# A change to a kernel

A Trainium2 kernel in raw Bass. Each change is traced through the code before it is run; then its result is given, and at the end why.

## The inputs

From the reference program:

~~~python
kernel_name = 'mk_gnn_ffn_d1_gnn_r32_b0f516'
~~~

The reference program's inputs, by name, type and shape:

~~~text
x: float32 [3125, 256]
src: int32 [53125]
dst: int32 [53125]
L0_gnn_Wq: float32 [256, 256]
L0_gnn_bq: float32 [256]
L0_gnn_Wk: float32 [256, 256]
L0_gnn_bk: float32 [256]
L0_gnn_Wv: float32 [256, 256]
L0_gnn_bv: float32 [256]
L0_gnn_Wskip: float32 [256, 256]
L0_gnn_bskip: float32 [256]
L0_gnn_ln1_g: float32 [256]
L0_gnn_ln1_b: float32 [256]
L0_gnn_W1: float32 [256, 1024]
L0_gnn_b1: float32 [1024]
L0_gnn_W2: float32 [1024, 256]
L0_gnn_b2: float32 [256]
L0_gnn_ln2_g: float32 [256]
L0_gnn_ln2_b: float32 [256]
L0_ffn_Wr: float32 [256, 8]
L0_ffn_br: float32 [8]
L0_ffn_W1: float32 [8, 256, 256]
L0_ffn_b1: float32 [8, 256]
L0_ffn_g1: float32 [8, 256]
L0_ffn_be1: float32 [8, 256]
L0_ffn_m1: float32 [8, 256]
L0_ffn_v1: float32 [8, 256]
L0_ffn_W2: float32 [8, 256, 256]
L0_ffn_b2: float32 [8, 256]
L0_ffn_g2: float32 [8, 256]
L0_ffn_be2: float32 [8, 256]
L0_ffn_m2: float32 [8, 256]
L0_ffn_v2: float32 [8, 256]
L0_ffn_Wo: float32 [8, 256, 256]
L0_ffn_bo: float32 [8, 256]
~~~

## The kernel

This version passes the check below. Parts that the changes do not touch are left out, as marked.

~~~python
from contextlib import ExitStack
import concourse.bass as bass
from concourse import mybir
F32 = mybir.dt.float32
BF16 = mybir.dt.bfloat16
F32R = mybir.dt.float32r
I32 = mybir.dt.int32
ALU = mybir.AluOpType
ACT = mybir.ActivationFunctionType
AX = mybir.AxisListType
P = 128
N, HID, E = 3125, 256, 53125
H, D = 4, 64
FF = 4 * HID
NB, BP = 25, 125
KC = HID // P
# ... lines 17 to 19 left out
TG, TP = 2, TILES // 2
# ... lines 21 to 23 left out
SG, SP_ = 2, STEPS // 2
# ... lines 25 to 28 left out
HW_ = D + 1
HALFW = H * HW_
# ... lines 31 to 36 left out
NQ, NA, NO = 4, 2, 4
GU = 5
G = NB // GU
# ... lines 40 to 42 left out
NE = 8
GNP = GN + 1
HALVES_P = [(0, 314), (314, GNP)]
NP = 2 * NE
# ... lines 47 to 51 left out
def project(nc, ctx, io, keep):
    c = ExitStack()
    with c:
# ... lines 55 to 58 left out
        def sem(name):
            return ctx.enter_context(nc.semaphore(name))
        xs = sb("xs", [BP, NB, HID])
        wqk = sb("wqk", [P, KC, 2 * HID])
        wvs = sb("wvs", [P, KC, 2 * HID])
# ... lines 64 to 71 left out
        xnT = sb("xnT", [P, 2, KC, BP])
# ... lines 73 to 85 left out
        before = sb("before", [TP, TG, NB])
# ... lines 87 to 106 left out
        psT = [pb(f"psT{b}", [P, 512]) for b in range(2)]
# ... lines 108 to 117 left out
        s_q, s_rest, s_row, s_pad = sem("s_q"), sem("s_rest"), sem("s_row"), sem("s_pad")
# ... lines 119 to 167 left out
        def _(pool):
# ... lines 169 to 176 left out
            nc.gpsimd.memset(mh[:, :], -0.5).then_inc(s_pad, 1)
            nc.gpsimd.memset(kvst[:, :, :], 0.0).then_inc(s_pad, 1)
            pool.wait_ge(s_pad, 1)
# ... lines 180 to 189 left out
            def split(t, b, first_use):
                pool.wait_ge(s_qh, t + 1)
                nc.gpsimd.tensor_tensor(r32[:, b, :], q32[:, b, :], q3[:, 0, bass.ds(t, 1), :].rearrange("p a d -> p (a d)"),
                                        ALU.subtract).then_inc(s_r1, 1)
                pool.wait_ge(s_qm, t + 1)
                nc.gpsimd.tensor_tensor(q3[:, 2, bass.ds(t, 1), :].rearrange("p a d -> p (a d)"), r32[:, b, :],
                                        q3[:, 1, bass.ds(t, 1), :].rearrange("p a d -> p (a d)"),
                                        ALU.subtract).then_inc(s_ql, 1)
            with pool.Fori(0, NB - 1, 2) as t:
                split(t, 0, False)
                split(t + 1, 1, False)
            split(NB - 1, 0, False)
        @block.scalar
        def _(act):
            def part(t, b):
                act.wait_ge(s_tr, t + 1)
                nc.scalar.activation(xnT[:, b, :, :], psT[b][:, 0:KC * BP].rearrange("p (k n) -> p k n", k=KC),
                                     ACT.Copy).then_inc(s_xt, 1)
            def high(t, b):
                act.wait_ge(s_q, t + 1)
                nc.scalar.activation(q3[:, 0, bass.ds(t, 1), :].rearrange("p a d -> p (a d)"), q32[:, b, :],
                                     ACT.Copy).then_inc(s_qh, 1)
            def middle(t, b):
                act.wait_ge(s_r1, t + 1)
                nc.scalar.activation(q3[:, 1, bass.ds(t, 1), :].rearrange("p a d -> p (a d)"), r32[:, b, :],
                                     ACT.Copy).then_inc(s_qm, 1)
            part(0, 0)
            with act.Fori(0, NB - 1, 2) as t:
                part(t + 1, 1)
                high(t, 0)
                middle(t, 0)
                part(t + 2, 0)
                high(t + 1, 1)
                middle(t + 1, 1)
            high(NB - 1, 0)
            middle(NB - 1, 0)
        @block.tensor
        def _(pe):
            pe.wait_ge(s_const, 4)
            pe.wait_ge(s_tab, 7)
            for g in range(TG):
                last = nc.tensor.matmul(psX[0][0:NB, 0:1], before[:, g, :], ones[0:TP, 0:1], start=(g == 0), stop=(g == TG - 1))
            last.then_inc(s_tabpe, 1)
# ... lines 233 to 237 left out
            def rows(t, b):
                pe.wait_ge(s_xn, t + 1)
                for k in range(KC):
                    last = nc.tensor.transpose(psT[b][:, k * BP:(k + 1) * BP], xn[:, b, k * P:(k + 1) * P],
                                               ident[0:BP, 0:BP])
                last.then_inc(s_tr, 1)
            def products(t, b, fresh):
# ... lines 245 to 247 left out
                for w, ps in ((wqk, psW[b][0]), (wvs, psW[b][1])):
                    for k in range(KC):
                        last = nc.tensor.matmul(ps[0:BP, :], xnT[:, b, k, :], w[:, k, :], start=(k == 0), stop=(k == KC - 1))
                last.then_inc(s_pr, 1)
# ... lines 252 to 264 left out
            for k, ps in ((0, psW[0][0]), (1, psW[0][1]), (2, psW[1][0])):
                for l in range(LT):
                    for g in range(SG):
                        a = drel[:, g, l * P:(l + 1) * P] if k == 1 else grec[:, g, k * TL + l * P:k * TL + (l + 1) * P]
                        at = l * STEPS + g * SP_
                        nc.tensor.transpose(ps[:, at:at + SP_], a, ident[0:SP_, 0:SP_])
            for k, ps in ((0, psT[0]), (1, psT[1]), (2, psW[1][1])):
                for l in range(LT):
                    for g in range(SG):
                        at = l * STEPS + g * SP_
                        last = nc.tensor.matmul(ps[0:1, at:at + SP_], mins[:, k, l, g:g + 1], ident[0:SP_, 0:SP_],
                                                start=True, stop=True)
            last.then_inc(s_tabpe, 1)
        @block.vector
        def _(dve):
# ... lines 280 to 319 left out
            dve.wait_ge(s_pad, 2)
# ... lines 321 to 373 left out
            def as_made(ps, n):
                return ps[0:n, 0:LT * STEPS].rearrange("p (l s) -> p l s", l=LT)
# ... lines 376 to 381 left out
            nc.vector.tensor_copy(by_step(pbrow[:, :]), as_made(psT[1], 1)).then_inc(s_tab, 1)
# ... lines 383 to 386 left out
            for h in range(H):
                for l in range(LT):
                    nc.vector.tensor_copy(keep["fwd"][:, :, h, 1 + l:W + 1:LT],
                                          psT[0][0:1, l * STEPS:(l + 1) * STEPS].rearrange("p (c j) -> p c j", c=C))
# ... lines 391 to 397 left out
def attend(nc, ctx, io, keep):
    c = ExitStack()
    with c:
# ... lines 401 to 404 left out
        def sem(name):
            return ctx.enter_context(nc.semaphore(name))
# ... lines 407 to 462 left out
        def live(i, j, fresh, lag=0):
# ... lines 464 to 517 left out
        def _(act):
            def at(i, j, fresh):
                m = CR * i + j // CP - 1
                jj = j % CP
                if staged(i, j, fresh):
                    if jj == 0:
                        act.wait_ge(s_mp, NT * m + T_IN)
                        nc.scalar.activation(nrow[:, 0:P], psM[0:R, P:2 * P], ACT.Copy).then_inc(s_nrow, 1)
                    if jj == 6:
                        act.wait_ge(s_mv, NV * m + V_FMIN)
                        nc.scalar.activation(fx[:, :], fm[:, :], ACT.Exp, scale=SCALE).then_inc(s_fx, 1)
                        act.wait_ge(s_mv, NV * m + V_DIFF)
                        out = ring[:, :, (j // CP - 1) % CR, :].rearrange("p w (h e) -> p h w e", h=H)[:, :, :, D]
                        nc.scalar.activation(out, dif[:, :, :], ACT.Exp, scale=SCALE).then_inc(s_exp, 1)
                if live(i, j, fresh, PV_LAG):
# ... lines 533 to 535 left out
                    for k in range(LT):
                        for h in range(H):
                            row = ring[:, LT * (sj % CP) + k, sj // CP, h * HW_:(h + 1) * HW_]
                            last = nc.scalar.activation(row[:, 0:D], row[:, 0:D], ACT.Copy, scale=row[:, D:HW_])
                    last.then_inc(s_pv, 1)
            walk(act, at)
        @block.tensor
        def _(pe):
            pe.wait_ge(s_set, 5)
            def expand(i, j, fresh):
# ... lines 546 to 551 left out
                for k in range(LT):
                    w = LT * jj + k
                    for part in range(3):
                        last = nc.tensor.matmul(psQ[j % NQ][:, k * HID:(k + 1) * HID], ohT[par][:, w * P:(w + 1) * P],
                                                q3[:, part, bass.ds(blk, 1), :].rearrange("p a d -> p (a d)"),
                                                start=(part == 0), stop=(part == 2))
                last.then_inc(s_qe, 1)
            def rest(i, j, fresh):
# ... lines 560 to 562 left out
                if live(i, j, fresh, SUM_LAG):
# ... lines 564 to 569 left out
                    for k in range(LT):
                        last = nc.tensor.matmul(psA[sj % NA][0:BP, 0:HALFW], oh[:, sj % NO, k, :],
                                                ring[:, LT * (sj % CP) + k, sj // CP, :], start=(k == 0), stop=(k == LT - 1))
                    last.then_inc(s_agg, 1)
# ... lines 574 to 755 left out
def mlp(nc, ctx, io, keep):
    c = ExitStack()
    with c:
# ... lines 759 to 762 left out
        def sem(name):
            return ctx.enter_context(nc.semaphore(name))
# ... lines 765 to 767 left out
        w1 = sb("w1", [P, KC, FF])
# ... lines 769 to 783 left out
        hT = sb("hT", [P, KC, GN])
# ... lines 785 to 799 left out
        psT = [pb(f"psT2{b}", [P, 512]) for b in range(2)]
        psF = [pb(f"psF{b}", [P, 512]) for b in range(3)]
# ... lines 802 to 820 left out
        def _(sp):
            def group(g, fresh):
                if not fresh:
                    sp.wait_ge(s_resu, g)
                sp.dma_start(res[:, :, :], res_v[:, bass.ds(g, 1), :, :].rearrange("p g u d -> p (g u) d")).then_inc(s_res, 16)
                if not fresh:
                    sp.wait_ge(s_xinu, g)
                sp.dma_start(xin[:, :, :], x_v[:, bass.ds(g, 1), :, :].rearrange("p g u d -> p (g u) d")).then_inc(s_xin, 16)
            group(0, True)
            for k, a in enumerate(("v1", "v2")):
# ... lines 831 to 836 left out
            for k, a in enumerate(("b1", "g1", "be1", "m1", "b2", "g2", "be2", "m2")):
# ... lines 838 to 846 left out
            with sp.Fori(1, G) as g:
                group(g, False)
                store(g - 1)
            store(G - 1)
            sp.wait_ge(s_x1o, 16 * G)
        @block.gpsimd
        def _(pool):
# ... lines 854 to 860 left out
            def root(g, k, m, s_m, s_v, s_r, out=None):
# ... lines 862 to 865 left out
                nc.gpsimd.tensor_tensor(rs[:, k, :] if out is None else out, ve[:, k, :], mh[:, :], ALU.pow).then_inc(s_r, 1)
# ... lines 867 to 869 left out
            with pool.Fori(0, G - 1) as g:
# ... lines 871 to 873 left out
            root(G - 1, 1, mv2, s_mv2, s_ve2, s_rs2)
            root3(G - 1)
        @block.scalar
        def _(act):
            def columns(g):
                for u in range(GU):
                    act.wait_ge(s_tr, GU * g + u + 1)
                    nc.scalar.activation(hT[:, :, u * BP:(u + 1) * BP],
                                         psT[u % 2][:, 0:KC * BP].rearrange("p (k n) -> p k n", k=KC), ACT.Copy).then_inc(s_hT, 1)
            def gelu(g, fresh):
                if not fresh:
                    act.wait_ge(s_fo, GU * g)
                for n, (m, (a, b)) in enumerate((m, ab) for m in range(FC) for ab in HALVES):
                    act.wait_ge(s_ff, 2 * FC * g + n + 1)
                    nc.scalar.activation(gT[:, m, a:b], psF[n % 3][:, 0:b - a], ACT.Gelu, bias=b1c[:, m:m + 1]).then_inc(s_ge, 1)
            columns(0)
            act.wait_ge(s_bc, 1)
            gelu(0, True)
            with act.Fori(1, G) as g:
                columns(g)
                gelu(g, False)
        @block.tensor
        def _(pe):
            def columns(g, fresh):
                pe.wait_ge(s_h, g + 1)
                for u in range(GU):
                    if not (fresh and u < 2):
                        pe.wait_ge(s_hT, GU * g + max(u - 1, 0))
                    for k in range(KC):
                        last = nc.tensor.transpose(psT[u % 2][:, k * BP:(k + 1) * BP], h[:, u, k * P:(k + 1) * P],
                                                   ident[0:BP, 0:BP])
                    last.then_inc(s_tr, 1)
            def first(g, fresh):
                pe.wait_ge(s_hT, GU * g + GU)
                for n, (m, (a, b)) in enumerate((m, ab) for m in range(FC) for ab in HALVES):
                    if not (fresh and n < 3):
                        pe.wait_ge(s_ge, 2 * FC * g + n - 2)
                    for k in range(KC):
                        last = nc.tensor.matmul(psF[n % 3][:, 0:b - a], w1[:, k, m * P:(m + 1) * P], hT[:, k, a:b],
                                                start=(k == 0), stop=(k == KC - 1))
                    last.then_inc(s_ff, 1)
            def second(g, fresh):
                pe.wait_ge(s_ge, 2 * FC * g + 2 * FC)
                for u in range(GU):
                    if not (fresh and u < 2):
                        pe.wait_ge(s_y, GU * g + max(u - 1, 0))
                    for m in range(FC):
                        last = nc.tensor.matmul(psO[u % 2][0:BP, 0:HID], gT[:, m, u * BP:(u + 1) * BP], w2[:, m, :],
                                                start=(m == 0), stop=(m == FC - 1))
                    last.then_inc(s_fo, 1)
            pe.wait_ge(s_row, 96)
            nc.tensor.transpose(psB[:, 0:FC], b1r[:, :], ident[0:FC, 0:FC]).then_inc(s_bt, 1)
            columns(0, True)
# ... lines 927 to 931 left out
            for k in range(4):
                last = nc.tensor.transpose(psB[:, 64 + k * NP:64 + (k + 1) * NP], sc[:, k, :], ident[0:NP, 0:NP])
            last.then_inc(s_scp, 1)
            columns(1, False)
            second(0, True)
            with pe.Fori(1, G - 1) as g:
                first(g, False)
                columns(g + 1, False)
                second(g, False)
            first(G - 1, False)
            second(G - 1, False)
        @block.vector
        def _(dve):
# ... lines 945 to 955 left out
            def norm1(g, fresh):
# ... lines 957 to 973 left out
                for u in range(GU):
                    last = nc.vector.tensor_scalar(y[:, u, :], y[:, u, :], mv[:, u, 0:1], rs[:, 0, u:u + 1],
                                                   ALU.subtract, ALU.mult)
                last.then_inc(s_ln1, 1)
# ... lines 978 to 985 left out
            def norm2(g):
# ... lines 987 to 994 left out
                dve.wait_ge(s_ln2, K2 * g + GU)
                held(dve, s_turn[1])
                for u in range(GU):
                    nc.vector.bn_aggr(mv2[:, u, :], st2[:, u, :]).then_inc(s_mv2, 1)
                dve.wait_ge(s_rs2, g + 1)
                for u in range(GU):
                    last = nc.vector.tensor_scalar(z[:, u, :], z[:, u, :], mv2[:, u, 0:1], rs[:, 1, u:u + 1],
                                                   ALU.subtract, ALU.mult)
                last.then_inc(s_ln2, 1)
                dve.wait_ge(s_ln2, K2 * g + GU + 1)
                nc.vector.tensor_tensor(z[:, :, :], z[:, :, :], rows(g2b), ALU.mult).then_inc(s_ln2, 1)
                dve.wait_ge(s_ln2, K2 * g + GU + 2)
                nc.vector.tensor_tensor(z[:, :, :], z[:, :, :], rows(be2), ALU.add).then_inc(s_ln2, 1)
                dve.wait_ge(s_ln2, K2 * g + GU + 3)
                dve.wait_ge(s_xin, 16 * g + 16)
                nc.vector.tensor_tensor(x1[:, bass.ds(GU * g, GU), :], z[:, :, :], xin[:, :, :], ALU.add).then_inc(s_xinu, 1)
                dve.wait_ge(s_xinu, g + 1)
                held(dve, s_turn[1])
                for u in range(GU):
                    nc.vector.bn_stats(st2[:, u, :], x1[:, bass.ds(GU * g + u, 1), :].rearrange("p t d -> p (t d)")).then_inc(s_st3, 1)
                dve.wait_ge(s_st3, GU * g + GU)
                held(dve, s_turn[1])
                for u in range(GU):
                    nc.vector.bn_aggr(mvs[:, u, :], st2[:, u, :]).then_inc(s_mvs, 1)
                dve.wait_ge(s_mvs, GU * g + GU)
                nc.vector.tensor_copy(mv3[:, bass.ds(GU * g, GU), :], mvs[:, :, :]).then_inc(s_mv3, 1)
            norm1(0, True)
            dve.wait_ge(s_prm, 128)
            dve.wait_ge(s_hvl, 16)
            for l in range(2):
                nc.vector.tensor_tensor(sc[:, 2 * l, :], prm[:, 4 * l + 1, :], hv[:, l, :], ALU.mult).then_inc(s_sc, 1)
                nc.vector.tensor_tensor(tmp[:, l, :], prm[:, 4 * l, :], prm[:, 4 * l + 3, :], ALU.subtract).then_inc(s_sc, 1)
            dve.wait_ge(s_sc, 4)
            for l in range(2):
                nc.vector.tensor_tensor(tmp[:, l, :], tmp[:, l, :], sc[:, 2 * l, :], ALU.mult).then_inc(s_tm, 1)
            dve.wait_ge(s_tm, 2)
            for l in range(2):
                nc.vector.tensor_tensor(sc[:, 2 * l + 1, :], tmp[:, l, :], prm[:, 4 * l + 2, :], ALU.add).then_inc(s_sc, 1)
            dve.wait_ge(s_scp, 1)
            nc.vector.tensor_copy(keep["scT"][:, :, :], psB[:, 64:64 + 4 * NP].rearrange("p (k n) -> p k n", k=4)).then_inc(s_scT, 1)
            with dve.Fori(0, G - 1) as g:
                norm1(g + 1, False)
                norm2(g)
            norm2(G - 1)
def experts(nc, ctx, io, keep):
    c = ExitStack()
    with c:
        def sb(name, shape, dt=F32):
            return c.enter_context(nc.sbuf_tensor(name, shape, dt))
        def pb(name, shape):
            return c.enter_context(nc.psum_tensor(name, shape, F32))
        def sem(name):
            return ctx.enter_context(nc.semaphore(name))
        ident, mv3, rs3, scT = keep["ident"], keep["mv3"], keep["rs3"], keep["scT"]
        wh = [sb(f"wh{l}", [P, NE, KC, HID], F32R) for l in range(3)]
        wl = [sb(f"wl{l}", [P, NE, KC, HID], F32R) for l in range(3)]
        we = sb("we", [P, 2, 3, KC, HID])
        wr = sb("wr", [P, KC, NE])
        wrh = sb("wrh", [P, KC, NE], F32R)
        wrl = sb("wrl", [P, KC, NE], F32R)
        br = sb("br", [BP, NE])
        bo = sb("bo", [NE, HID])
        xg = sb("xg", [BP, GU, HID])
        xres = sb("xres", [BP, GU, HID])
        xf = sb("xf", [P, 2, KC, BP])
        xh = sb("xh", [P, KC, GNP], F32R)
        xl = sb("xl", [P, KC, GNP], F32R)
        lg = sb("lg", [BP, GU, NE])
        mx = sb("mx", [BP, GU])
        ex = sb("ex", [BP, GU, NE])
        sm = sb("sm", [BP, GU])
        wt = sb("wt", [BP, GU, NE])
        wT = sb("wT", [NE, GN])
        hf = sb("hf", [P, 4, 314])
        h1h = sb("h1h", [P, 2, KC, GNP], F32R)
        h1l = sb("h1l", [P, 2, KC, GNP], F32R)
        h2h = sb("h2h", [P, KC, GNP], F32R)
        h2l = sb("h2l", [P, KC, GNP], F32R)
        o = sb("o", [BP, GU, HID])
        psT = [pb(f"psT3{b}", [P, 512]) for b in range(2)]
# ... lines 1075 to 1081 stand in the diff
        s_sm, s_tm = sem("e_sm"), sem("e_tm")
        s_turn = sem("e_turn_pool")
        s_f, s_r, s_l3, s_cb, s_out = sem("e_f"), sem("e_r"), sem("e_l3"), sem("e_cb"), sem("e_out")
        x1_v = io["x1"].rearrange("(g u p) d -> p g u d", p=BP, u=GU)
        out_v = io["out"].rearrange("(g u p) d -> p g u d", p=BP, u=GU)
        jobs = [(1, 0)] + [j for e in range(NE) for j in (([(1, e + 1)] if e + 1 < NE else []) + [(2, e)])]
        NJ = len(jobs)
# ... lines 1089 to 1094 stand in the diff
            def load(g, to, s):
                sp.dma_start(to[:, :, :], x1_v[:, bass.ds(g, 1), :, :].rearrange("p g u d -> p (g u) d")).then_inc(s, 16)
            def weights(e):
                if e >= 2:
                    sp.wait_ge(s_wl, 3 * e - 3)
                for l, a in enumerate(("W1", "W2", "Wo")):
                    sp.dma_start(we[:, e % 2, l, :, :], io["L0_ffn_" + a][e].rearrange("(k p) n -> p k n", p=P)).then_inc(s_we[e % 2], 16)
            load(0, xg, s_xgl)
            weights(0)
            sp.dma_start(wr[:, :, :], io["L0_ffn_Wr"].rearrange("(k p) e -> p k e", p=P)).then_inc(s_wr, 16)
            sp.dma_start(br[:, :], io["L0_ffn_br"].partition_broadcast(BP)).then_inc(s_wr, 16)
            sp.dma_start(bo[:, :], io["L0_ffn_bo"]).then_inc(s_wr, 16)
            weights(1)
            load(0, xres, s_xrl)
            sp.wait_ge(s_tr, GU)
            load(1, xg, s_xgl)
            for e in range(2, NE):
                weights(e)
            def group(g, left):
                if left >= 1:
                    sp.wait_ge(s_cb, IT * g + GU)
                    load(g + 1, xres, s_xrl)
                if left >= 2:
                    sp.wait_ge(s_tr, GU * g + 2 * GU)
                    load(g + 2, xg, s_xgl)
                sp.wait_ge(s_cb, IT * g + IT)
                sp.dma_start(out_v[:, bass.ds(g, 1), :, :].rearrange("p g u d -> p (g u) d"), o[:, :, :]).then_inc(s_out, 16)
            with sp.Fori(0, G - 2) as g:
                group(g, 2)
            group(G - 2, 1)
            group(G - 1, 0)
            sp.wait_ge(s_out, 16 * G)
        @block.gpsimd
        def _(pool):
            nc.gpsimd.memset(xf[:, 0, 0, 0:2], 0.0).then_inc(s_pad, 1)
# ... lines 1130 to 1195 stand in the diff
                        pe.wait_ge(s_xT, GU * g + u - 1)
                    for k in range(KC):
                        last = nc.tensor.transpose(psT[u % 2][:, k * BP:(k + 1) * BP], xg[:, u, k * P:(k + 1) * P],
                                                   ident[0:BP, 0:BP])
                    last.then_inc(s_tr, 1)
            def split_product(out, ws, xs, first=True, last=True):
                n = [(k, i) for k in range(KC) for i in ((1, 0), (0, 1), (0, 0))]
                n.sort(key=lambda ki: ki[1] == (0, 0))
                for at, (k, (iw, ix)) in enumerate(n):
                    mm = nc.tensor.matmul(out, ws(k)[iw], xs(k)[ix], start=(at == 0), stop=(at == len(n) - 1))
                return mm
            def router(g):
                pe.wait_ge(s_xT, GU * g + GU)
                pe.wait_ge(s_xl, GU * g + GU)
                for u in range(GU):
                    c0, c1 = u * BP, (u + 1) * BP
                    last = split_product(psT[0][0:BP, 256 + u * NE:256 + (u + 1) * NE],
                                         lambda k: (xh[:, k, c0:c1], xl[:, k, c0:c1]), lambda k: (wrh[:, k, :], wrl[:, k, :]))
                last.then_inc(s_lg, 1)
            def weights(g):
                pe.wait_ge(s_wt, g + 1)
                for b, us in ((0, (0, 1, 2)), (1, (3, 4))):
                    for n, u in enumerate(us):
                        last = nc.tensor.transpose(psT[b][0:NE, n * BP:(n + 1) * BP], wt[:, u, :], ident[0:BP, 0:BP])
                    last.then_inc(s_wtp, 1)
            def biases(g):
                pe.wait_ge(s_wT, 2 * g + 2)
                for u in range(GU):
                    if u < 2:
                        if not (isinstance(g, int) and g == 0):
                            pe.wait_ge(s_cb, IT * g)
                    else:
                        pe.wait_ge(s_cb, IT * g + u - 1)
                    nc.tensor.matmul(psO[u % 2][0:BP, 0:HID], wT[:, u * BP:(u + 1) * BP], bo[:, :], start=True, stop=True
                                     ).then_inc(s_l3, 1)
            def third(g, e):
                q = jobs.index((2, e))
                pe.wait_ge(s_rl, JF * NJ * g + JF * q + JF)
                if isinstance(g, int) and g == 0:
                    pe.wait_ge(s_wl, 3 * e + 3)
                for u in range(GU):
                    n = GU * (e + 1) + u
                    c0, c1 = u * BP, (u + 1) * BP
                    pe.wait_ge(s_cb, IT * g + n - 1)
# ... lines 1240 to 1247 stand in the diff
                    if fresh:
                        pe.wait_ge(s_wl, 3 * e + layer)
                    for n, (m, a, b) in enumerate(parts):
                        if q or not fresh:
                            pe.wait_ge(s_r, JF * NJ * g + JF * (q - 1) + n + 1)
                        split_product(
                            psF[n][:, 0:b - a],
                            lambda k: (wh[layer - 1][:, e, k, m * P:(m + 1) * P], wl[layer - 1][:, e, k, m * P:(m + 1) * P]),
                            lambda k: (xh[:, k, a:b], xl[:, k, a:b]) if layer == 1
                            else (h1h[:, e % 2, k, a:b], h1l[:, e % 2, k, a:b])).then_inc(s_f, 1)
                    if q == 1:
# ... lines 1259 to 1270 stand in the diff
            group(0, True, False)
            with pe.Fori(1, G - 1) as g:
                group(g, False, False)
            group(G - 1, False, True)
        @block.vector
        def _(dve):
            def normal(g):
                dve.wait_ge(s_xgl, 16 * g + 16)
                for u in range(GU):
                    last = nc.vector.tensor_scalar(xg[:, u, :], xg[:, u, :],
                                                   mv3[:, bass.ds(GU * g + u, 1), 0:1].rearrange("p t s -> p (t s)"),
                                                   rs3[:, bass.ds(GU * g + u, 1)], ALU.subtract, ALU.mult)
                last.then_inc(s_xg, 1)
            def softmax(g):
                dve.wait_ge(s_lg, g + 1)
                nc.vector.tensor_tensor(lg[:, :, :], psT[0][0:BP, 256:256 + GU * NE].rearrange("p (u e) -> p u e", u=GU),
                                        br[:, :].unsqueeze(1).broadcast_to([BP, GU, NE]), ALU.add).then_inc(s_sx, 1)
                dve.wait_ge(s_sx, 3 * g + 1)
                nc.vector.tensor_reduce(mx[:, :], lg[:, :, :], AX.X, ALU.max).then_inc(s_sx, 1)
                dve.wait_ge(s_sx, 3 * g + 2)
                nc.vector.tensor_tensor(lg[:, :, :], lg[:, :, :], mx[:, :].unsqueeze(2).broadcast_to([BP, GU, NE]),
                                        ALU.subtract).then_inc(s_sx, 1)
                dve.wait_ge(s_ex, g + 1)
                nc.vector.tensor_reduce(sm[:, :], ex[:, :, :], AX.X, ALU.add).then_inc(s_sm, 1)
                dve.wait_ge(s_sm, 2 * g + 1)
                nc.vector.reciprocal(mx[:, :], sm[:, :]).then_inc(s_sm, 1)
# ... lines 1297 to 1314 stand in the diff
                        nc.vector.tensor_tensor(o[:, u, :], ps, xres[:, u, :], ALU.add).then_inc(s_cb, 1)
                    else:
# ... lines 1317 to 1322 stand in the diff
                    nc.vector.tensor_copy(wh[l][:, e, :, :], we[:, e % 2, l, :, :]).then_inc(s_wh, 1)
                for l in range(3):
# ... lines 1325 to 1345 stand in the diff
    io["roots"] = nc.dram_tensor("variance_roots", [2, NE * HID], F32, kind="Internal").ap()
    io["x1"] = nc.dram_tensor("after_graph_layer", [N, HID], F32, kind="Internal").ap()
    io["res"] = nc.dram_tensor("residual", [N, HID], F32, kind="Internal").ap()
    io["rec"] = nc.dram_tensor("tile_records", [TILES, 3 * TL], F32, kind="Internal").ap()
    io["drel"] = nc.dram_tensor("step_destinations", [STEPS, TL], BF16, kind="Internal").ap()
    with ExitStack() as ctx:
        keep = {}
        def sb(stack, name, shape, dt=F32):
            keep[name] = stack.enter_context(nc.sbuf_tensor("k_" + name, shape, dt))
        sb(ctx, "ident", [P, P])
        sb(ctx, "iotaF", [P, P])
        sb(ctx, "iotaP", [P, 1])
        sb(ctx, "one", [1, 1])
        sb(ctx, "ones", [P, 1])
        sb(ctx, "mv3", [BP, NB, 2])
        sb(ctx, "rs3", [BP, NB])
        sb(ctx, "scT", [P, 4, NP])
        with ExitStack() as summed:
            sb(summed, "acc", [BP, NB, HALFW])
            with ExitStack() as graph:
                sb(graph, "q3", [BP, 3, NB, HID], BF16)
                sb(graph, "brow", [1, STEPS], I32)
                sb(graph, "srcI", [P, LT * STEPS], I32)
                for n in ("dstR", "startN", "valN"):
                    sb(graph, n, [P, LT * STEPS])
                for n in ("fwd", "bwd"):
                    sb(graph, n, [1, C, H, W + 1], BF16)
                sb(graph, "nxt", [1, C, H, W], BF16)
                project(nc, ctx, io, keep)
                attend(nc, ctx, io, keep)
            mlp(nc, ctx, io, keep)
        experts(nc, ctx, io, keep)
_INS = ["x", "src", "dst"] + ["L0_gnn_" + n for n in (
    "Wq", "bq", "Wk", "bk", "Wv", "bv", "Wskip", "bskip", "ln1_g", "ln1_b", "W1", "b1", "W2", "b2", "ln2_g", "ln2_b")] + [
    "L0_ffn_" + n for n in ("Wr", "br", "W1", "b1", "g1", "be1", "m1", "v1", "W2", "b2", "g2", "be2", "m2", "v2", "Wo", "bo")]
def kernel(**inputs):
    import numpy as _np
    import concourse.bacc as _bacc
    from concourse import mybir as _mybir
    from concourse.bass_utils import run_bass_kernel_spmd as _run
    nc = _bacc.Bacc("TRN2", target_bir_lowering=False, num_devices=1)
    arrays, io = {}, {}
    for name in _INS:
        a = _np.ascontiguousarray(inputs[name])
        arrays[f"in_{name}"] = a
        io[name] = nc.dram_tensor(f"in_{name}", a.shape, _mybir.dt.from_np(a.dtype), kind="ExternalInput").ap()
    io["out"] = nc.dram_tensor("out_0", (N, HID), _mybir.dt.float32, kind="ExternalOutput").ap()
    build(nc, io)
    r = _run(nc, [arrays], core_ids=[0])
    return r.results[0]["out_0"]
~~~

## The check

Each version is built for the chip and then run in the instruction-level simulator with its race detector on. The run must end, and the outputs must be finite and agree with the reference within bounds. A version can fail by a data race, a semaphore race, a deadlock, NaN or inf, wrong values, a read of memory that it has not written, or a refusal by the build. The simulator fills memory that was never written with NaN and refuses most reads of bytes that still belong to an earlier tile. The race detector takes semaphore waits and drains, with what follows from them, as order. Queue order serves between TensorE's matmuls and transposes, except in the row-tile case below; on another engine it does not order a compute instruction's write after an earlier compute instruction's read, whatever the distance. It also counts as data races, when nothing orders them, two engines on one PSUM bank and 32-partition quadrant, reads included; two matmuls from different row tiles of one tiling mode into one bank and quadrant; and two Pool instructions in which different Q7 cores both read or both write the same 16 partitions, the cores being counted from each operand's start partition. A wait on an engine's compute instruction covers its earlier compute instructions. Most reads of SBUF or PSUM bytes last written under another tensor's name are refused, padding included.

## Change 1, to the kernel above

~~~diff
--- before.py
+++ after.py
@@ -1075,7 +1075,7 @@
         psF = [pb(f"psF3{b}", [P, 512]) for b in range(4)]
         psO = [pb(f"psO3{b}", [P, 512]) for b in range(2)]
         s_wr, s_pad, s_wh, s_wl, s_wrs = sem("e_wr"), sem("e_pad"), sem("e_wh"), sem("e_wl"), sem("e_wrs")
-        s_xl, s_rl = sem("e_xl"), sem("e_rl")
+        s_xh, s_xl, s_rh, s_rl = sem("e_xh"), sem("e_xl"), sem("e_rh"), sem("e_rl")
         s_we, s_xgl, s_xrl = [sem("e_we0"), sem("e_we1")], sem("e_xgl"), sem("e_xrl")
         s_xg, s_tr, s_xT, s_lg = sem("e_xg"), sem("e_tr"), sem("e_xT"), sem("e_lg")
         s_sx, s_ex, s_wt, s_wtp, s_wT = sem("e_sx"), sem("e_ex"), sem("e_wt"), sem("e_wtp"), sem("e_wT")
@@ -1089,6 +1089,12 @@
         JF = 4
         parts = [(m, a, b) for m in range(KC) for a, b in HALVES_P]
         IT = GU * (NE + 1)
+        def in_turn(job, columns, last_group):
+            for q in range(NJ):
+                job(q)
+                if not last_group and q in COLUMNS:
+                    columns(COLUMNS[q])
+        COLUMNS = {NJ - 3: (0, 1, 2, 3), NJ - 2: (4,)}
         block = c.enter_context(nc.Block())
         @block.sync
         def _(sp):
@@ -1130,66 +1136,62 @@
             pool.wait_ge(s_pad, 1)
             for t in (xh, xl):
                 nc.gpsimd.tensor_copy(t[:, :, GN:GNP], xf[:, 0, 0:1, 0:2].rearrange("p a n -> p n a")).then_inc(s_pad, 1)
-            def columns(g):
-                for u in range(GU):
-                    pool.wait_ge(s_xT, GU * g + u + 1)
+            def columns(g, us):
+                for u in us:
+                    pool.wait_ge(s_xh, GU * g + u + 1)
                     held(pool, s_turn)
                     nc.gpsimd.tensor_tensor(xl[:, :, u * BP:(u + 1) * BP], xf[:, u % 2, :, :], xh[:, :, u * BP:(u + 1) * BP],
                                             ALU.subtract).then_inc(s_xl, 1)
             def group(g, last_group):
-                for q, (layer, e) in enumerate(jobs):
-                    if q == NJ - 2 and not last_group:
-                        columns(g + 1)
+                def job(q):
+                    layer, e = jobs[q]
                     for n, (m, a, b) in enumerate(parts):
-                        pool.wait_ge(s_r, JF * NJ * g + JF * q + n + 1)
+                        pool.wait_ge(s_rh, JF * NJ * g + JF * q + n + 1)
                         held(pool, s_turn)
                         high = h1h[:, e % 2, m, a:b] if layer == 1 else h2h[:, m, a:b]
                         low = h1l[:, e % 2, m, a:b] if layer == 1 else h2l[:, m, a:b]
                         nc.gpsimd.tensor_tensor(low, hf[:, n, 0:b - a], high, ALU.subtract).then_inc(s_rl, 1)
-            columns(0)
+                in_turn(job, lambda us: columns(g + 1, us), last_group)
+            columns(0, range(GU))
             with pool.Fori(0, G - 1) as g:
                 group(g, False)
             group(G - 1, True)
         @block.scalar
         def _(act):
-            def columns(g, fresh=False):
-                for u in range(GU):
+            def columns(g, us, fresh=False):
+                for u in us:
                     act.wait_ge(s_tr, GU * g + u + 1)
                     if not (fresh and u < 2):
                         act.wait_ge(s_xl, GU * g + u - 1)
-                    ps = psT[u % 2][:, 0:KC * BP].rearrange("p (k n) -> p k n", k=KC)
-                    nc.scalar.activation(xh[:, :, u * BP:(u + 1) * BP], ps, ACT.Copy)
-                    nc.scalar.activation(xf[:, u % 2, :, :], ps, ACT.Copy).then_inc(s_xT, 1)
+                    nc.scalar.activation(xf[:, u % 2, :, :], psT[u % 2][:, 0:KC * BP].rearrange("p (k n) -> p k n", k=KC),
+                                         ACT.Copy).then_inc(s_xT, 1)
             def router(g):
                 act.wait_ge(s_sx, 3 * g + 3)
                 nc.scalar.activation(ex[:, :, :], lg[:, :, :], ACT.Exp).then_inc(s_ex, 1)
             def group(g, fresh, last_group):
-                for q, (layer, e) in enumerate(jobs):
+                def job(q):
+                    layer, e = jobs[q]
                     if q == 1:
                         router(g)
-                    if q == NJ - 2 and not last_group:
-                        columns(g + 1)
+                    col = 2 * e
                     for n, (m, a, b) in enumerate(parts):
                         act.wait_ge(s_f, JF * NJ * g + JF * q + n + 1)
                         if not (fresh and q == 0):
                             act.wait_ge(s_rl, JF * NJ * g + JF * (q - 1) + n + 1)
-                        high = h1h[:, e % 2, m, a:b] if layer == 1 else h2h[:, m, a:b]
-                        col = 2 * e + m
-                        for out in (high, hf[:, n, 0:b - a]):
-                            last = nc.scalar.activation(out, psF[n][:, 0:b - a], ACT.Relu, bias=scT[:, 2 * layer - 1, col:col + 1],
-                                                        scale=scT[:, 2 * layer - 2, col:col + 1])
-                        last.then_inc(s_r, 1)
-            act.wait_ge(s_pad, 3)
-            columns(0, True)
+                        nc.scalar.activation(hf[:, n, 0:b - a], psF[n][:, 0:b - a], ACT.Relu,
+                                             bias=scT[:, 2 * layer - 1, col + m:col + m + 1],
+                                             scale=scT[:, 2 * layer - 2, col + m:col + m + 1]).then_inc(s_r, 1)
+                in_turn(job, lambda us: columns(g + 1, us), last_group)
+            columns(0, range(GU), True)
             group(0, True, False)
             with act.Fori(1, G - 1) as g:
                 group(g, False, False)
             group(G - 1, False, True)
         @block.tensor
         def _(pe):
-            def columns(g):
+            def columns(g, us):
                 pe.wait_ge(s_xg, g + 1)
-                for u in range(GU):
+                for u in us:
                     if u < 2 and not (isinstance(g, int) and g == 0):
                         pe.wait_ge(s_wT, 2 * g)
                     if u >= 2:
@@ -1240,8 +1242,9 @@
                     split_product(psO[n % 2][0:BP, 0:HID], lambda k: (h2h[:, k, c0:c1], h2l[:, k, c0:c1]),
                                   lambda k: (wh[2][:, e, k, :], wl[2][:, e, k, :])).then_inc(s_l3, 1)
             def group(g, fresh, last_group):
-                for q, (layer, e) in enumerate(jobs):
-                    if layer == 2 and e >= 1:
+                def job(q):
+                    layer, e = jobs[q]
+                    if layer == 2 and e >= 1 and (q != NJ - 2 or last_group):
                         third(g, e - 1)
                     if layer == 2:
                         pe.wait_ge(s_rl, JF * NJ * g + JF * jobs.index((1, e)) + JF)
@@ -1259,12 +1262,18 @@
                         weights(g)
                     if q == 2:
                         biases(g)
-                    if (layer, e) == (1, NE - 1) and not last_group:
-                        columns(g + 1)
+                def next_columns(us):
+                    if 0 in us:
+                        columns(g + 1, us[:2])
+                        third(g, jobs[NJ - 2][1] - 1)
+                        columns(g + 1, us[2:])
+                    else:
+                        columns(g + 1, us)
+                in_turn(job, next_columns, last_group)
                 third(g, NE - 1)
                 if not last_group:
                     router(g + 1)
-            columns(0)
+            columns(0, range(GU))
             pe.wait_ge(s_wr, 48)
             pe.wait_ge(s_wrs, 2)
             router(0)
@@ -1297,18 +1306,18 @@
                 dve.wait_ge(s_sm, 2 * g + 2)
                 nc.vector.tensor_tensor(wt[:, :, :], ex[:, :, :], mx[:, :].unsqueeze(2).broadcast_to([BP, GU, NE]),
                                         ALU.mult).then_inc(s_wt, 1)
+            def transposed(g):
                 dve.wait_ge(s_wtp, 2 * g + 1)
                 nc.vector.tensor_copy(wT[:, 0:3 * BP], psT[0][0:NE, 0:3 * BP]).then_inc(s_wT, 1)
                 dve.wait_ge(s_wtp, 2 * g + 2)
                 nc.vector.tensor_copy(wT[:, 3 * BP:GN], psT[1][0:NE, 0:2 * BP]).then_inc(s_wT, 1)
-            def sums(g, fresh):
-                if not fresh:
-                    dve.wait_ge(s_out, 16 * g)
-                dve.wait_ge(s_xrl, 16 * g + 16)
-                for n in range(IT):
-                    u, e = n % GU, n // GU - 1
-                    if fresh and u == 0 and e + 3 < NE:
-                        split(e + 3)
+            def columns(g, us):
+                for u in us:
+                    dve.wait_ge(s_xT, GU * g + u + 1)
+                    nc.vector.tensor_copy(xh[:, :, u * BP:(u + 1) * BP], xf[:, u % 2, :, :]).then_inc(s_xh, 1)
+            def sums(g, e):
+                for u in range(GU):
+                    n = GU * (e + 1) + u
                     dve.wait_ge(s_l3, IT * g + n + 1)
                     ps = psO[n % 2][0:BP, 0:HID]
                     if e < 0:
@@ -1317,6 +1326,30 @@
                         dve.wait_ge(s_cb, IT * g + n + 1 - GU)
                         nc.vector.scalar_tensor_tensor(out=o[:, u, :], in0=ps, scalar=wt[:, u, e:e + 1], in1=o[:, u, :],
                                                        op0=ALU.mult, op1=ALU.add).then_inc(s_cb, 1)
+            def group(g, fresh, last_group):
+                def job(q):
+                    layer, e = jobs[q]
+                    if layer == 2 and e >= 1:
+                        sums(g, e - 1)
+                    for n, (m, a, b) in enumerate(parts):
+                        dve.wait_ge(s_r, JF * NJ * g + JF * q + n + 1)
+                        high = h1h[:, e % 2, m, a:b] if layer == 1 else h2h[:, m, a:b]
+                        nc.vector.tensor_copy(high, hf[:, n, 0:b - a]).then_inc(s_rh, 1)
+                    if q == 0:
+                        softmax(g)
+                    if q == 1:
+                        transposed(g)
+                    if q == 2:
+                        if not fresh:
+                            dve.wait_ge(s_out, 16 * g)
+                        dve.wait_ge(s_xrl, 16 * g + 16)
+                        sums(g, -1)
+                    if fresh and layer == 1 and 1 <= e < NE - 1:
+                        split(e + 1)
+                    if q == 4 and not last_group:
+                        normal(g + 1)
+                in_turn(job, lambda us: columns(g + 1, us), last_group)
+                sums(g, NE - 1)
             def split(e):
                 for l in range(3):
                     dve.wait_ge(s_we[e % 2], 48 * (e // 2) + 48)
@@ -1325,21 +1358,17 @@
                     dve.wait_ge(s_wh, 3 * e + l + 1)
                     nc.vector.tensor_tensor(wl[l][:, e, :, :], we[:, e % 2, l, :, :], wh[l][:, e, :, :], ALU.subtract).then_inc(s_wl, 1)
             normal(0)
-            split(0)
+            columns(0, range(GU))
             dve.wait_ge(s_wr, 48)
             nc.vector.tensor_copy(wrh[:, :, :], wr[:, :, :]).then_inc(s_wrs, 1)
             dve.wait_ge(s_wrs, 1)
             nc.vector.tensor_tensor(wrl[:, :, :], wr[:, :, :], wrh[:, :, :], ALU.subtract).then_inc(s_wrs, 1)
+            split(0)
             split(1)
-            softmax(0)
-            normal(1)
-            sums(0, True)
+            group(0, True, False)
             with dve.Fori(1, G - 1) as g:
-                softmax(g)
-                normal(g + 1)
-                sums(g, False)
-            softmax(G - 1)
-            sums(G - 1, False)
+                group(g, False, False)
+            group(G - 1, False, True)
 def build(nc, io):
     io = dict(io)
     io["kv"] = nc.dram_tensor("kv_rows", [N, KVW], F32, kind="Internal").ap()
~~~

### Trace

1. The diff, hunk by hunk. All of it is in `experts`.
   - Semaphores: `s_xh` and `s_rh` are new.
   - `in_turn` and `COLUMNS = {NJ - 3: (0,1,2,3), NJ - 2: (4,)}` are new and are shared by PE, ACT, Pool and DVE.
   - Pool: `columns` waits on `s_xh`, and the job loop waits on `s_rh`.
   - ACT: from PSUM it now writes only `xf` and `hf`. The high halves `xh`, `h1h`, `h2h` leave it, and `act.wait_ge(s_pad, 3)` is removed.
   - PE: `columns(g, us)` takes units, `third` for job NJ-2 moves, and `next_columns` is new.
   - DVE: `transposed` is split off `softmax`. `columns` and the high copies are added, `sums(g, e)` goes by expert, and splits and `normal(g + 1)` move into `group`.

2. Job numbers. `jobs` is (1,0), (1,1), (2,0), (1,2), (2,1), ..., (1,7), (2,6), (2,7), so NJ = 16. Job 12 is (2,5), 13 is (1,7), 14 is (2,6) and 15 is (2,7). `COLUMNS` is {13: (0,1,2,3), 14: (4,)}. IT = 5 * 9 = 45.

3. New operands. DVE `tensor_copy` of fp32 SBUF `xf` or `hf` into F32R `xh`, `h1h`, `h2h` has the form already used for `wh`. `hf[:, n, 0:b - a]` and `high` both hold b-a columns. ACT reads PSUM and writes SBUF. No operand here is illegal and no buffer is added.

4. First group's columns. DVE `columns(0)` waits `s_xT >= u + 1`. For u = 2, ACT needs `s_xl >= 1`, Pool needs `s_xh >= 1`, and DVE increments that after unit 0. PE for u = 2 waits `s_xT >= 1`. The chain advances through u = 4. When ACT reuses `xf[:, 0]` at u = 2, `s_xl >= 1` covers Pool's read, and Pool's own `s_xh` wait covers DVE's read. These units run through.

5. At a group change, does ACT's weaker count suffice? For u = 0 of group g+1 it is `s_xl >= 5g + 4`, while `xf[:, 0]` was last read for unit 5g+4, which needs 5g+5. ACT also waits for `s_tr`, and PE reached those transposes after `router(g)`, which waited `s_xl >= GU * g + GU`. That line closes it.

6. Removed wait. What did `act.wait_ge(s_pad, 3)` order? Pool first does `memset(xf[:, 0, 0, 0:2], 0.0).then_inc(s_pad, 1)`. It then runs two copies, into the pad columns of `xh` and `xl`, both reading `xf[:, 0, 0:1, 0:2]`, each with an increment. So the value 3 meant that the memset and both reads were complete. ACT's first write, u = 0, is `xf[:, 0, :, :]` with KC*BP elements per partition, and it contains those same bytes.

7. Does another chain reach ACT from Pool? ACT's u = 0 waits only for `s_tr >= 1`, since `fresh and u < 2` skips `s_xl`. `s_tr` comes from PE after `s_xg >= 1`. `s_xg` comes from DVE `normal(0)` after `s_xgl >= 16`, and that from SP `load(0, xg, s_xgl)`, which follows no Pool wait. The block opens before all of this, and the Pool memset is inside it. The only remaining wait on `s_pad` in `experts` is Pool's own, at 1. The engines are unsynchronized apart from semaphores, as the Trainium skill's architecture page states. So Pool's memset and ACT's write form an unordered write-write pair, and Pool's two reads against ACT's write are unordered too. The race exists whatever the actual times.

8. Pad columns as read by PE. Layer-1 products read up to GNP. `router(0)` waits `s_xl >= 5`, Pool increments `s_xl` after its pad copies, and a wait on an engine's compute instruction covers its earlier compute instructions. The pad reads are ordered. The fault stays with `xf`.

9. Overwriting `xh` for group g+1. DVE reaches it after job 13, where it waited for all four `s_r`. ACT raised those after `s_f`, and job 13 is the last layer-1 job. PE has therefore finished with `xh`. Pool's write of `xl` comes after `s_rh` of job 13, which follows the same chain.

10. Reuse of `hf` and `h1h`. ACT waits `s_rl` of job q-1 before rewriting `hf[:, n]`, and Pool's `s_rh` wait puts DVE's copy before that. For `psF`, PE waits `s_r` of job q-1, and `psF` now has one ACT reader. For `h2h`, with group 0 as example: job 14 rewrites the buffer `third(5)` reads. DVE's wait on job 14's `s_r` leads through `s_f` to PE's job 14, issued after `next_columns`. MATMULs complete in program order, so `third(5)` is finished.

11. Liveness after job 13. PE issues `columns(g+1, (0,1))`, then `third(g, 5)`, then `columns(g+1, (2,3))`. In `third(5)`, n = 30 + u, and the wait is `s_cb >= 45g + n - 1`: 29, 30, 31, 32, 33. DVE's count by then comes from `sums(-1)` with 5 and `sums(0)` to `sums(4)` with 25, the last at job 12. That makes 30, so PE halts at u = 2 needing 31.

12. Can DVE supply 31? `sums(g, 5)` stands at the start of DVE's job 14. Before it, `in_turn` runs DVE `columns(g+1, (0,1,2,3))`. Its u = 2 needs `s_xT >= 5(g+1) + 3`, ACT needs `s_tr` of u = 2, and PE issues that transpose only after `third(5)`. PE waits for DVE and DVE waits, through ACT, for PE. At g = 0 the counters stand at `s_cb` = 30 and `s_xT` = 7 against 31 and 8. This is a certain deadlock in group 0.

13. Remaining moves, briefly. `split(2)` follows job 1, and PE needs `s_wl >= 7` at job 3, which is satisfiable. `softmax(0)` at job 0 meets ACT's `router` at job 1 and PE's `weights` at job 1. `transposed` precedes `biases`. `normal(1)` at job 4 needs `load(1, xg)`, which SP issues after `s_tr >= 5`. None of these blocks.

14. Ranking. Two faults hold on every schedule. The unordered `xf` accesses occur at ACT's first instruction of `experts`, long before job 13 of group 0, where the cycle closes. With the race detector on, the data race should be met first, and the deadlock is the runner-up should the report come only from how the run ends.

Verdict before the run: it fails with a data race (chance of passing: 2 in 100).

### Result

The version failed with a data race.

~~~text
RaceCondition: Single-core race (core 0)
WRITE(xf) without proper synchronization with prior op READ(xf) which is Pool instruction #628, but this WRITE is only synchronized with Pool instructions through #625.
Prior Instruction I-9981 :  PL TensorCopy out=[dt.float32r@xl_set+625:[[1252, 128], [626, 2]]] in=[dt.float32@xf_set:[[500, 128], [1, 2]]]  update:S[e_pad]++1
Current Instruction I-10550 : ACT Activation wait:S[e_tr]>=1 out=[dt.float32@xf_set:[[500, 128], [1, 250]]] in=[dt.float32@psT30_set:[[512, 128], [1, 250]], 0, 1, 0] func=ActivationFunctionType.Copy  update:S[e_xT]++1
~~~

## Trying a fix

Steps 6 and 7: the READ(xf) by Pool #628, incrementing e_pad, is the xl pad copy; I-10550 is ACT's u = 0 write, waiting only on e_tr. Restore its s_pad wait. Steps 11 and 12 hold too: mirror PE's order on DVE by placing sums(g, 5) between units 1 and 2.

~~~diff
--- before.py
+++ after.py
@@ -1183,4 +1183,5 @@
                                              scale=scT[:, 2 * layer - 2, col + m:col + m + 1]).then_inc(s_r, 1)
                 in_turn(job, lambda us: columns(g + 1, us), last_group)
+            act.wait_ge(s_pad, 3)
             columns(0, range(GU), True)
             group(0, True, False)
@@ -1330,5 +1331,5 @@
                 def job(q):
                     layer, e = jobs[q]
-                    if layer == 2 and e >= 1:
+                    if layer == 2 and e >= 1 and (q != NJ - 2 or last_group):
                         sums(g, e - 1)
                     for n, (m, a, b) in enumerate(parts):
@@ -1349,5 +1350,12 @@
                     if q == 4 and not last_group:
                         normal(g + 1)
-                in_turn(job, lambda us: columns(g + 1, us), last_group)
+                def next_columns(us):
+                    if 0 in us:
+                        columns(g + 1, us[:2])
+                        sums(g, jobs[NJ - 2][1] - 1)
+                        columns(g + 1, us[2:])
+                    else:
+                        columns(g + 1, us)
+                in_turn(job, next_columns, last_group)
                 sums(g, NE - 1)
             def split(e):
~~~

The value 3 of s_pad covers the memset and both pad copies before ACT writes xf. DVE now raises s_cb from 30 to 35 while PE runs third(5), so PE reaches unit 2. The guard keeps those five sums from running twice, and the last group keeps them in job 14. No count or buffer grows. The remaining risk is a further race or cycle in the rearranged jobs, since the run stopped before them. Chance of passing: 86 in 100.

The patched version passed the check.

The run confirms that the patched version has neither the race on `xf` nor a deadlock; it was not run on a chip. The first hunk cures the race. Hunks 2 and 3 mend the cycle counted in the trace, and no run tested them alone. ACT's first write can no longer overlap Pool's pad copies, and DVE's units 2 and 3 now follow five sums. PE could instead run `third` after unit 3, which gives up its interleaving.

## Why change 1 failed

The deciding rule, semaphore waits as order between engines, is the check's, and the Trainium skill's overview says the same of the engines. Before the change, `act.wait_ge(s_pad, 3)` placed ACT's first write of `xf` after Pool's memset and both pad copies.

A chip could be harmed: a late memset would zero two real elements of `xf` in each partition, and these could reach the results. Late copies would fill the pads with nonzero data, but by the printed lines that reaches only the pad column, which `third` does not read. How likely that timing is was not measured.

For the cycle the rule is that a wait must be reachable from increments that do not themselves depend on it.

The trace in hindsight. The forecast of the failure was right, by the right cause. Steps 6 and 7 decided it. The message names a copy's read against ACT's write; the memset pair follows from the code and is not named.

The deadlock of steps 11 and 12 follows from the code, but the failing run ended before it. The patched version's matching order on DVE passes, which agrees with those steps without testing them alone.

To carry over. When a change moves an engine's early writes elsewhere and drops a start-up wait with them, list every access that the wait covered. For each access that the engine still makes to those bytes, check whether another chain of waits orders it against the other engine's reads and writes. When one engine's work is reordered around a handshake, recount the partner engine's order too.
